# A change to a kernel

A Trainium2 kernel in raw Bass. Each change is traced through the code before it is run; then its result is given, and at the end why.

## The inputs

From the reference program:

~~~python
kernel_name = 'mk_vit_tower_cls_d1_tok_img768_r4_6aee12'
~~~

The reference program's inputs, by name, type and shape:

~~~text
x: float32 [64, 3, 224, 224]
cls_tok: float32 [1, 1, 192]
L0_tok_ln1_g: float32 [768]
L0_tok_ln1_b: float32 [768]
L0_tok_W_proj: float32 [768, 192]
L0_tok_b_proj: float32 [192]
L0_tok_ln2_g: float32 [192]
L0_tok_ln2_b: float32 [192]
L0_tok_pos_embedding: float32 [1, 197, 192]
L0_tok_cls_token: float32 [1, 1, 192]
L0_attn_qkv_w: float32 [2304, 192]
L0_attn_proj_w: float32 [192, 768]
L0_attn_proj_b: float32 [192]
L0_attn_tab_kv: float32 [30, 64]
L0_attn_tab_kh: float32 [30, 64]
L0_attn_tab_vv: float32 [30, 64]
L0_attn_tab_vh: float32 [30, 64]
L0_ffn_w_fc_sh: float32 [192, 192]
L0_ffn_w_proj_sh: float32 [192, 192]
L0_ffn_w1: float32 [8, 192, 192]
L0_ffn_w2: float32 [8, 192, 192]
L0_ffn_router_w: float32 [8, 192]
L0_ffn_balance_bias: float32 [8]
~~~

## The kernel

This version passes the check below. Parts that the changes do not touch are left out, as marked.

~~~python
import numpy as np
import concourse.bass as bass
from concourse import mybir
from contextlib import ExitStack
fp32 = mybir.dt.float32
ALU = mybir.AluOpType
ACT = mybir.ActivationFunctionType
AX = mybir.AxisListType
B, CH, IMG, PATCH = 64, 3, 224, 16
SIDE = IMG // PATCH
NTOK = SIDE * SIDE + 2
DIM = 192
# ... lines 13 to 15 left out
EXPERTS = 8
EPS = 1e-5
# ... lines 18 to 20 left out
GT = GB * NTOK
HALF = NTOK // 2
TILES = 2 * GB
PRIMED = 1
C0, C1 = 128, DIM - 128
class Steps:
    def __init__(self, eng, sem, base=0):
        self.eng, self.sem, self.base, self.n = eng, sem, base, 0
    def did(self, ins):
        ins.then_inc(self.sem, 1)
        self.n += 1
    def settle(self):
        self.eng.wait_ge(self.sem, self.base + self.n)
    def settle_apart(self, passed):
        self.settle()
        self.eng.sem_inc(passed, 1)
class Memory:
    def __init__(self, nc, ctx, stage):
        self.nc, self.ctx, self.stage = nc, ctx, stage
    def sb(self, name, shape, dt=fp32):
        return self.ctx.enter_context(self.nc.sbuf_tensor(f"{self.stage}_{name}", shape, dt))
    def bank(self, name):
        return self.ctx.enter_context(self.nc.psum_tensor(f"{self.stage}_{name}", [128, 512], fp32))
    def sem(self, name):
        return self.ctx.enter_context(self.nc.semaphore(f"{self.stage}_{name}"))
def view(ap, dims, offset=0):
    return bass.AP(tensor=ap.tensor, offset=ap.offset + offset, ap=[list(ap.ap[0])] + [list(d) for d in dims])
def make_identity(pool, nc, ident, sem):
    nc.gpsimd.memset(ident[:, :], 0.0).then_inc(sem, 1)
    pool.wait_ge(sem, 1)
    nc.gpsimd.affine_select(out=ident[:, :], in_=ident[:, :], compare_op=ALU.not_equal, fill=1.0, base=0,
                            pattern=[[-1, 128]], channel_multiplier=1).then_inc(sem, 1)
def tokens_stage(nc, x, cls_tok, ln1_g, ln1_b, w_proj, b_proj, ln2_g, ln2_b, pos, cls_token, hidden0):
    P = GB * SIDE
    KC = PDIM // 128
    XROW = PATCH * IMG
    with ExitStack() as ctx:
# ... lines 58 to 67 left out
        eps = m.sb("eps", [128, 1])
# ... lines 69 to 72 left out
        rows = m.sb("rows", [P, 2, SIDE, DIM])
# ... lines 74 to 76 left out
        t_bank = [[m.bank(f"t{v}{i}") for i in range(2)] for v in range(2)]
        y_bank = [m.bank(f"y{v}") for v in range(2)]
        pixels_in = [m.sem(f"pixels_in{s}") for s in range(2)]
        consts_in, ident_made = m.sem("consts_in"), m.sem("ident_made")
        bias_full, w_scaled = m.sem("bias_full"), m.sem("w_scaled")
        dve_step, pool_step, passed = m.sem("dve_step"), m.sem("pool_step"), m.sem("passed")
        mv1_made, sd1_made, shift1_made = m.sem("mv1_made"), m.sem("sd1_made"), m.sem("shift1_made")
        mv2_made, sd2_made, y_made = m.sem("mv2_made"), m.sem("sd2_made"), m.sem("y_made")
        normed_made, turned, patchT_made, projected = (m.sem("normed_made"), m.sem("turned"), m.sem("patchT_made"),
                                                       m.sem("projected"))
        rows_normed, rows_made = m.sem("rows_normed"), m.sem("rows_made")
        rows_out = [m.sem(f"rows_out{s}") for s in range(2)]
        b1x_made, cls_made, cls_out, posb_made = m.sem("b1x_made"), m.sem("cls_made"), m.sem("cls_out"), m.sem("posb_made")
# ... lines 90 to 92 left out
        with nc.Block() as block:
            @block.sync
            def _(sp):
                for s in (*rows_out, turned, patchT_made, y_made, rows_normed):
                    sp.sem_inc(s, PRIMED)
                def load(g, s):
                    for j in range(GB):
                        sp.dma_start(pixels[SIDE * j:SIDE * (j + 1), s, :, :],
                                     x_rows[bass.ds(g * GB + j, 1)].rearrange("a r c n -> (a r) c n")
                                     ).then_inc(pixels_in[s], 16)
                def store(g, s):
                    sp.wait_ge(rows_made, g + 1)
                    for j in range(GB):
                        sp.dma_start(hid_rows[bass.ds(g * GB + j, 1)].rearrange("a r w d -> (a r) w d"),
                                     rows[SIDE * j:SIDE * (j + 1), s, :, :]).then_inc(rows_out[s], 16)
                load(0, 0)
                load(1, 1)
                with sp.Fori(0, (GROUPS - 2) // 2) as pair:
                    gg = pair * 2
                    for s in range(2):
                        sp.wait_ge(normed_made, (gg + s + 1) * SIDE)
                        load(gg + s + 2, s)
                        store(gg + s, s)
                sp.sem_inc(pixels_in[0], 16 * GB)
                for s in range(2):
                    store(GROUPS - 2 + s, s)
                for s in range(2):
                    sp.wait_ge(rows_out[s], 16 * GB * (GROUPS // 2) + PRIMED)
            @block.scalar
            def _(act):
                act.wait_ge(b1x_made, 1)
                def deviation1(n):
                    act.wait_ge(mv1_made, n)
                    nc.scalar.activation(rstd1[:, :, :], mv1[:, :, 1:2], ACT.Sqrt, bias=eps[0:P, :]).then_inc(sd1_made, 1)
                def normalise(s, wv, t):
                    v = wv % 2
                    if wv >= 2:
                        act.wait_ge(turned, t - 1 + PRIMED)
# ... lines 131 to 134 left out
                with act.Fori(0, GROUPS // 2) as pair:
                    gg = pair * 2
                    for s in range(2):
# ... lines 138 to 140 left out
                        for wv in range(SIDE):
# ... lines 142 to 144 left out
                            act.wait_ge(turned, t + 1 + PRIMED)
# ... lines 146 to 152 left out
                        nc.scalar.activation(rstd2[:, :, :], mv2[:, :, 1:2], ACT.Sqrt, bias=eps[0:P, :]).then_inc(sd2_made, 1)
            @block.gpsimd
            def _(pool):
# ... lines 156 to 175 left out
                with pool.Fori(0, GROUPS // 2) as pair:
                    gg = pair * 2
                    for s in range(2):
                        g = gg + s
                        pool.wait_ge(rows_normed, g + 1 + PRIMED)
# ... lines 181 to 183 left out
                        nc.gpsimd.tensor_tensor(rows[:, s, :, :], rows[:, s, :, :], posb[:, :, :], ALU.add).then_inc(rows_made, 1)
                pool.wait_ge(cls_out, 16)
            @block.vector
            def _(dve):
# ... lines 188 to 222 left out
                with dve.Fori(0, GROUPS // 2) as pair:
                    gg = pair * 2
                    for s in range(2):
# ... lines 226 to 228 left out
                        dve.wait_ge(rows_normed, g + PRIMED)
                        for wv in range(SIDE + 1):
# ... lines 231 to 239 left out
                            if wv:
                                dve.wait_ge(y_made, t + 1 + PRIMED)
# ... lines 242 to 249 left out
                        dve.wait_ge(rows_out[s], gg * (8 * GB) + PRIMED)
# ... lines 251 to 257 left out
            def _(pe):
# ... lines 259 to 264 left out
                def turn(wv, t, g):
                    v = wv % 2
                    pe.wait_ge(normed_made, t + 1)
                    if wv >= 2:
                        pe.wait_ge(patchT_made, t - 1 + PRIMED)
                    else:
                        pe.wait_ge(patchT_made, g * SIDE + PRIMED)
                    for k in range(KC):
                        ins = nc.tensor.transpose(t_bank[v][k // 3][:, (k % 3) * P:(k % 3 + 1) * P],
                                                  normed[:, v, 128 * k:128 * (k + 1)], ident[0:P, 0:P])
                    ins.then_inc(turned, 1)
                def project(wv, t, g):
                    v = wv % 2
                    pe.wait_ge(patchT_made, t + 1 + PRIMED)
                    if wv >= 2:
                        pe.wait_ge(y_made, t - 1 + PRIMED)
                    else:
                        pe.wait_ge(y_made, g * SIDE + PRIMED)
# ... lines 283 to 292 left out
def attention_stage(nc, hidden0, qkv_w, proj_w, proj_b, tab_kv, tab_kh, tab_vv, tab_vh, hidden1):
# ... lines 294 to 297 left out
    HC = 396
# ... lines 299 to 301 left out
    with ExitStack() as ctx:
# ... lines 303 to 306 left out
        xT0, xT1 = m.sb("xT0", [C0, GT]), m.sb("xT1", [C1, GT])
# ... lines 308 to 326 left out
        eps = m.sb("eps", [128, 1])
        p_bank = [m.bank(f"p{i}") for i in range(2)]
        s_bank = [m.bank(f"s{i}") for i in range(2)]
        t_bank = [m.bank(f"t{i}") for i in range(2)]
        o_bank = [m.bank(f"o{i}") for i in range(2)]
        mv_made, sd_made = m.sem("mv_made"), m.sem("sd_made")
        consts_in, onehot_made, zeroed = m.sem("consts_in"), m.sem("onehot_made"), m.sem("zeroed")
        tables_in, tables_made, raw_in = m.sem("tables_in"), m.sem("tables_made"), [m.sem(f"raw_in{i}") for i in range(2)]
        hid_in, resid_made = m.sem("hid_in"), m.sem("resid_made")
        norm_made, dve_step, passed = m.sem("norm_made"), m.sem("dve_step"), m.sem("passed")
        full = [m.sem(f"full{i}") for i in range(2)]
        free = [m.sem(f"free{i}") for i in range(2)]
        prep_full, prep_free = m.sem("prep_full"), m.sem("prep_free")
        scores, peaks, exps, probs, turned, probT_made, outs, outs_used = (
            m.sem("scores"), m.sem("peaks"), m.sem("exps"), m.sem("probs"), m.sem("turned"), m.sem("probT_made"),
            m.sem("outs"), m.sem("outs_used"))
        hidden_out = m.sem("hidden_out")
# ... lines 344 to 353 left out
        def group_rhs(src, a):
            off, n, step = q_cols(a)
# ... lines 356 to 360 left out
        ROWSPAN = [(0, 57), (57, 56), (113, 56), (169, 29)]
# ... lines 362 to 381 left out
        with nc.Block() as block:
            @block.sync
            def _(sp):
                for s in (hidden_out, *free):
                    sp.sem_inc(s, PRIMED)
                sp.dma_start(hid[:, :, :], h0_tiles[:, 0:TILES, :]).then_inc(hid_in, 16)
                with sp.Fori(0, GROUPS) as g:
                    sp.wait_ge(norm_made, (g + 1) * TURN)
                    sp.wait_ge(resid_made, g + 1)
                    sp.dma_start(hid[:, :, :], h0_tiles[:, bass.ds(((g + 1) % GROUPS) * TILES, TILES), :]).then_inc(hid_in, 16)
                    for bank in range(2):
                        sp.wait_ge(free[bank], (g + 1) * G_JOBS + PRIMED)
                    sp.dma_start(h1_tiles[:, bass.ds(g * TILES, TILES), :], resid[:, :, :]).then_inc(hidden_out, 16)
                sp.wait_ge(hid_in, 16 * (GROUPS + 1))
                sp.wait_ge(hidden_out, 16 * GROUPS + PRIMED)
            @block.gpsimd
            def _(pool):
# ... lines 399 to 402 left out
                W = 1 + 15 * SIDE
                nc.gpsimd.memset(onehot[:, :], 0.0)
                nc.gpsimd.memset(rowhot[:, :], 1.0).then_inc(onehot_made, 1)
                cols = onehot[:, 1:W].rearrange("p (r c) -> p r c", c=SIDE)
                for n, (dst, pattern, base, mult, op, fill) in enumerate((
# ... lines 408 to 413 left out
                    nc.gpsimd.affine_select(out=dst, in_=dst, compare_op=op, fill=fill, base=base, pattern=pattern,
                                            channel_multiplier=mult).then_inc(onehot_made, 1)
# ... lines 416 to 441 left out
                with pool.Fori(0, GROUPS) as g:
                    pool.wait_ge(hid_in, g * 16 + 16)
                    pool.wait_ge(hidden_out, g * 16 + PRIMED)
# ... lines 445 to 447 left out
            def _(act):
                for n, (kind, t) in enumerate(prep_jobs()):
# ... lines 450 to 454 left out
                    else:
                        act.dma_start(dst[:, 0:128], proj_w[0:128, 128 * t:128 * t + 128]).then_inc(raw_in[n % 2], 16)
                        act.dma_start(dst[0:C1, 128:256], proj_w[128:DIM, 128 * t:128 * t + 128]).then_inc(raw_in[n % 2], 16)
                act.wait_ge(tables_made, 1)
                act.wait_ge(mv_made, 1)
                nc.scalar.activation(sd[:, :, :], mv[:, :, 1:2], ACT.Sqrt, bias=eps[0:HALF, :]).then_inc(sd_made, 1)
                with act.Fori(0, GROUPS) as g:
                    base = g * G_JOBS
                    def job(kind, p, j):
# ... lines 464 to 468 left out
                        if kind == "turn":
                            cols = slice(j * NTOK, (j + 1) * NTOK)
                            nc.scalar.activation(xT0[:, cols], bank[:, 0:NTOK], ACT.Copy)
                            ins = nc.scalar.activation(xT1[:, cols], bank[0:C1, NTOK:2 * NTOK], ACT.Copy)
                        elif j < 4:
                            cols = slice(j * HC, (j + 1) * HC)
# ... lines 475 to 477 left out
                        elif j < 8:
                            cols = slice((j - 4) * HC, (j - 3) * HC)
                            nc.scalar.activation(kx[0:64, s, 0, cols], bank[0:64, 0:HC], ACT.Copy)
                            ins = nc.scalar.activation(kx[64:128, s, 1, cols], bank[64:128, 0:HC], ACT.Copy)
                        elif j < 12:
                            first, n = ROWSPAN[j - 8]
# ... lines 484 to 493 left out
                    for i in range(STEPS + 2):
                        n = g * STEPS + i
                        if i < STEPS:
                            act.wait_ge(peaks, n + 1)
                            if i >= 2:
                                act.wait_ge(turned, n - 1)
# ... lines 500 to 506 left out
                        if i >= 2:
                            act.wait_ge(turned, n - 2 + 1)
# ... lines 509 to 513 left out
                    nc.scalar.activation(sd[:, :, :], mv[:, :, 1:2], ACT.Sqrt, bias=eps[0:HALF, :]).then_inc(sd_made, 1)
            @block.vector
            def _(dve):
# ... lines 517 to 538 left out
                for n, (kind, t) in enumerate(prep_jobs()):
                    dve.wait_ge(prep_full, n + 1)
                    bank = p_bank[n % 2]
                    if kind == "qkv":
                        nc.vector.tensor_copy(wT0[:, t // 6, t % 6, :], bank[:, 0:128])
                        nc.vector.tensor_copy(wT1[:, t // 6, t % 6, :], bank[0:C1, 128:256]).then_inc(prep_free, 1)
# ... lines 545 to 554 left out
                dve.wait_ge(hid_in, 16)
# ... lines 556 to 562 left out
                with dve.Fori(0, GROUPS) as g:
# ... lines 564 to 568 left out
                    for j in range(TURN):
# ... lines 570 to 574 left out
                        ins.then_inc(norm_made, 1)
                    def job(kind, p, j):
                        k, s = order[kind, p, j], p % 2
                        bank, up_to = p_bank[k % 2], base + k // 2 + 1
                        if kind == "first" and 12 <= j < 16:
                            span = COLBANKS[j - 12]
                            n = len(span)
                            if j == 12:
                                for b in range(2):
                                    dve.wait_ge(free[b], through(base, kind, p, 11, b) + PRIMED)
# ... lines 585 to 589 left out
                        elif kind == "last" and j < 4:
                            first, n = ROWSPAN[j]
# ... lines 592 to 596 left out
                        elif kind == "last" and j < 8:
                            span = COLBANKS[j - 4]
                            n = len(span)
                            if j == 4:
                                for b in range(2):
                                    dve.wait_ge(free[b], through(base, kind, p, 3, b) + PRIMED)
# ... lines 603 to 606 left out
                        elif kind == "last":
                            if p == 0:
                                dve.wait_ge(resid_made, g + 1)
                            elif j == 8:
                                for b in range(2):
                                    dve.wait_ge(free[b], through(base, kind, p - 1, 15, b) + PRIMED)
# ... lines 613 to 621 left out
                    for i in range(STEPS + 4):
# ... lines 623 to 627 left out
                        if i >= 4:
# ... lines 629 to 631 left out
                            cols = slice(b * NTOK, (b + 1) * NTOK)
                            lo, ext = (64, 32) if head else (0, 64)
# ... lines 634 to 648 left out
                        if 4 * UNIT <= i < 5 * UNIT:
                            t = i - 4 * UNIT
                            if t == 0:
                                dve.wait_ge(hid_in, (g + 2) * 16)
# ... lines 653 to 664 left out
            def _(pe):
                pe.wait_ge(onehot_made, 9)
                for n, (kind, t) in enumerate(prep_jobs()):
                    pe.wait_ge(raw_in[n % 2], 16 * sum(1 if k == "qkv" else 2 for k, _ in prep_jobs()[n % 2:n + 1:2]))
# ... lines 669 to 684 left out
                with pe.Fori(0, GROUPS) as g:
                    base = g * G_JOBS
                    def all_read(kind, p, j):
                        for b in range(2):
                            pe.wait_ge(free[b], through(base, kind, p, j, b) + PRIMED)
                    def job(kind, p, j):
                        k, s = order[kind, p, j], p % 2
                        bank = p_bank[k % 2]
                        if kind == "turn":
                            pe.wait_ge(norm_made, g * TURN + j + 1)
# ... lines 695 to 702 left out
                        pe.wait_ge(free[k % 2], base + k // 2 + PRIMED)
                        if kind == "turn":
                            for t in range(2):
                                src = norm[:, (2 * j + t) % 4, :]
                                nc.tensor.transpose(bank[:, t * HALF:(t + 1) * HALF], src[:, 0:C0], ident[0:HALF, 0:HALF])
                                ins = nc.tensor.transpose(bank[0:C1, NTOK + t * HALF:NTOK + (t + 1) * HALF], src[:, C0:DIM],
                                                          ident[0:HALF, 0:HALF])
                        elif kind == "first" and j < 8:
                            cols = slice(j % 4 * HC, (j % 4 + 1) * HC)
                            nc.tensor.matmul(bank[:, 0:HC], wT0[:, j // 4, p, :], xT0[:, cols], start=True, stop=False)
                            ins = nc.tensor.matmul(bank[:, 0:HC], wT1[:, j // 4, p, :], xT1[:, cols], start=False, stop=True)
                        elif kind == "first" and j < 12:
# ... lines 715 to 718 left out
                        elif kind == "first" and j < 16:
                            span = COLBANKS[j - 12]
                            n = len(span)
                            for i, c in enumerate(span):
                                ins = nc.tensor.matmul(view(bank[0:64, :], [[n * SIDE, GB], [1, SIDE]], i * SIDE), tq[:, 16 + 13 - c, :],
                                                       group_rhs(q2[:, :], 16 + 13 - c), start=True, stop=True)
                        elif kind == "first":
                            for t in range(4):
                                cols = slice((4 * (j - 16) + t) * HALF, (4 * (j - 16) + t + 1) * HALF)
                                out = bank[0:HALF, t * 128:(t + 1) * 128]
                                nc.tensor.matmul(out, xT0[:, cols], wT0[:, 2, p, :], start=True, stop=False)
                                ins = nc.tensor.matmul(out, xT1[:, cols], wT1[:, 2, p, :], start=False, stop=True)
# ... lines 731 to 735 left out
                        elif j < 8:
                            span = COLBANKS[j - 4]
                            n = len(span)
                            for i, c in enumerate(span):
                                ins = nc.tensor.matmul(view(bank[:, :], [[n * SIDE, GB], [1, SIDE]], i * SIDE), tv[:, 16 + 13 - c, :],
                                                       group_rhs(rx[:, s, :], 16 + 13 - c), start=True, stop=True)
                        else:
                            for t in range(2):
                                cols = slice((2 * (j - 8) + t) * HALF, (2 * (j - 8) + t + 1) * HALF)
                                ins = nc.tensor.matmul(bank[0:HALF, t * DIM:(t + 1) * DIM], oT[:, s, cols], pw[:, p, :],
# ... lines 746 to 749 left out
                    for i in range(STEPS + 3):
                        n = g * STEPS + i
                        if i < STEPS:
                            p, b, head = i // UNIT, i % UNIT // 2, i % 2
                            if i % UNIT == 0:
                                all_read("first", p, FIRST - 1)
# ... lines 756 to 764 left out
                        if 2 <= i < STEPS + 2:
# ... lines 766 to 769 left out
                            for k in range(2):
                                for h in range(2):
                                    ins = nc.tensor.transpose(
                                        t_bank[j % 2][0:HALF, k * NTOK + h * HALF:k * NTOK + (h + 1) * HALF],
                                        prob[:, j % 2, h, k * HALF:(k + 1) * HALF], ident[0:HALF, 0:HALF])
                            ins.then_inc(turned, 1)
# ... lines 776 to 782 left out
                            pe.wait_ge(probT_made, n - 3 + 1)
                            if i >= 5:
                                pe.wait_ge(outs_used, n - 4)
                            for k in range(2):
                                ins = nc.tensor.matmul(o_bank[j % 2][0:M, 0:NTOK], vx[:, p % 2, 2 * b + k, v0:v0 + M],
                                                       probT[:, j % 2, k * NTOK:(k + 1) * NTOK],
                                                       start=(k == 0), stop=(k == 1))
                            ins.then_inc(outs, 1)
                    for j in closing:
                        job(*j)
def experts_stage(nc, hidden1, w_fc_sh, w_proj_sh, w1, w2, router_w, balance_bias, out):
    TB = 3
    BT = TB * 128
    BLOCKS = B * NTOK // BT
# ... lines 797 to 827 stand in the diff
        h_tiles = hidden1.rearrange("b n d -> (b n) d").rearrange("(t p) d -> p t d", p=128)
        o_tiles = out.rearrange("b n d -> (b n) d").rearrange("(t p) d -> p t d", p=128)
        DOWNS = [(EXPERTS, [(12, 0, 128), (13, 0, 64)])]
# ... lines 831 to 840 stand in the diff
                def store(it, s):
                    sp.wait_ge(summed, (it + 1) * TB * MLPS + PRIMED)
# ... lines 843 to 880 stand in the diff
                        pool.wait_ge(relu_made[n % 2], it * (HT // 2) + n // 2 + 1 + PRIMED)
                        nc.gpsimd.tensor_tensor(hidden[0:rows, j, :], relu[0:rows, n % 4, :], relu[0:rows, n % 4, :], ALU.mult
# ... lines 883 to 913 stand in the diff
                    st.did(ins)
                    st.settle_apart(passed)
                    for t in range(TB):
                        ins = nc.vector.bn_aggr(mv[:, t, :], stat[:, t, :])
                    ins.then_inc(mv_made, 1)
# ... lines 919 to 930 stand in the diff
                    def wide(ap):
                        return view(ap, [[1, TB], [0, EXPERTS]])
                    def const(ap):
                        return view(ap, [[0, TB], [1, EXPERTS]])
                    dve.wait_ge(expo_made, it + 1)
                    step(nc.vector.tensor_scalar(expo[:, :, :], expo[:, :, :], 1.0, None, ALU.add))
                    step(nc.vector.reciprocal(sc[:, :, :], expo[:, :, :]))
                    step(nc.vector.tensor_tensor(sb_[:, :, :], sc[:, :, :], const(bb[:, :]), ALU.add))
                    cur = sb_
                    for pick in (first, second):
                        step(nc.vector.tensor_reduce(top[:, :, 0], cur[:, :, :], AX.X, ALU.max))
                        step(nc.vector.tensor_tensor(eq[:, :, :], cur[:, :, :], wide(top[:, :, 0]), ALU.is_equal))
                        step(nc.vector.tensor_tensor(eq[:, :, :], eq[:, :, :], const(ranks[:, :]), ALU.mult))
                        step(nc.vector.tensor_reduce(top[:, :, 0], eq[:, :, :], AX.X, ALU.max))
                        step(nc.vector.tensor_tensor(pick[:, :, :], eq[:, :, :], wide(top[:, :, 0]), ALU.is_equal))
                        if pick is first:
                            step(nc.vector.scalar_tensor_tensor(left[:, :, :], first[:, :, :], -1e30, sb_[:, :, :], ALU.mult, ALU.add))
                            cur = left
                    step(nc.vector.tensor_tensor(eq[:, :, :], first[:, :, :], second[:, :, :], ALU.add))
                    step(nc.vector.tensor_tensor(weight[:, :, :], eq[:, :, :], sc[:, :, :], ALU.mult))
# ... lines 951 to 1060 stand in the diff
    hidden1 = nc.dram_tensor("hidden1", [B, NTOK, DIM], fp32, kind="Internal").ap()
    tokens_stage(nc, x, cls_tok, ln1_g, ln1_b, w_proj, b_proj, ln2_g, ln2_b, pos, cls_token, hidden0)
    attention_stage(nc, hidden0, qkv_w, proj_w, proj_b, tab_kv, tab_kh, tab_vv, tab_vh, hidden1)
    experts_stage(nc, hidden1, w_fc_sh, w_proj_sh, w1, w2, router_w, balance_bias, out)
_INS = ['x', 'cls_tok', 'L0_tok_ln1_g', 'L0_tok_ln1_b', 'L0_tok_W_proj', 'L0_tok_b_proj', 'L0_tok_ln2_g',
        'L0_tok_ln2_b', 'L0_tok_pos_embedding', 'L0_tok_cls_token', 'L0_attn_qkv_w', 'L0_attn_proj_w',
        'L0_attn_proj_b', 'L0_attn_tab_kv', 'L0_attn_tab_kh', 'L0_attn_tab_vv', 'L0_attn_tab_vh',
        'L0_ffn_w_fc_sh', 'L0_ffn_w_proj_sh', 'L0_ffn_w1', 'L0_ffn_w2', 'L0_ffn_router_w', 'L0_ffn_balance_bias']
def kernel(**inputs):
    import concourse.bacc as bacc
    from concourse.bass_utils import run_bass_kernel_spmd
    nc = bacc.Bacc("TRN2", target_bir_lowering=False, num_devices=1)
    arrays, args = {}, []
    for name in _INS:
        a = np.ascontiguousarray(inputs[name])
# ... lines 1076 to 1081 left out
~~~

## The check

Each version is built for the chip and then run in the instruction-level simulator with its race detector on. The run must end, and the outputs must be finite and agree with the reference within bounds. A version can fail by a data race, a semaphore race, a deadlock, NaN or inf, wrong values, a read of memory that it has not written, or a refusal by the build. The simulator fills memory that was never written with NaN and refuses most reads of bytes that still belong to an earlier tile. The race detector takes semaphore waits and drains, with what follows from them, as order. Queue order serves between TensorE's matmuls and transposes, except in the row-tile case below; on another engine it does not order a compute instruction's write after an earlier compute instruction's read, whatever the distance. It also counts as data races, when nothing orders them, two engines on one PSUM bank and 32-partition quadrant, reads included; two matmuls from different row tiles of one tiling mode into one bank and quadrant; and two Pool instructions in which different Q7 cores both read or both write the same 16 partitions, the cores being counted from each operand's start partition. A wait on an engine's compute instruction covers its earlier compute instructions. Most reads of SBUF or PSUM bytes last written under another tensor's name are refused, padding included.

## Change 1, to the kernel above

~~~diff
--- before.py
+++ after.py
@@ -797,31 +797,36 @@
     MLPS = EXPERTS + 1
     HID = MLPS * DIM
     HT = (HID + 127) // 128
+    fp32r = mybir.dt.float32r
     with ExitStack() as ctx:
         m = Memory(nc, ctx, "ffn")
         hid = m.sb("hid", [128, 2, TB, DIM])
         norm = m.sb("norm", [128, TB, DIM])
         acc = m.sb("acc", [128, 2, TB, DIM])
-        xT0, xT1 = m.sb("xT0", [C0, 2, BT]), m.sb("xT1", [C1, 2, BT])
-        up0, up1 = m.sb("up0", [C0, HID]), m.sb("up1", [C1, HID])
+        x0h, x0l = m.sb("x0h", [C0, BT], fp32r), m.sb("x0l", [C0, BT], fp32r)
+        x1 = m.sb("x1", [128, BT], fp32r)
+        raw0, raw1 = m.sb("raw0", [C0, HID + EXPERTS]), m.sb("raw1", [C1, HID + EXPERTS])
+        w0h, w0l = m.sb("w0h", [C0, HID + EXPERTS], fp32r), m.sb("w0l", [C0, HID + EXPERTS], fp32r)
+        w1h, w1l = m.sb("w1h", [128, HID + EXPERTS], fp32r), m.sb("w1l", [128, HID + EXPERTS], fp32r)
         down = m.sb("down", [128, HT, DIM])
         hidden = m.sb("hidden", [128, HT, BT])
         relu = m.sb("relu", [128, 4, BT])
-        rw0, rw1 = m.sb("rw0", [C0, EXPERTS]), m.sb("rw1", [C1, EXPERTS])
         bb, ranks = m.sb("bb", [128, EXPERTS]), m.sb("ranks", [128, EXPERTS])
         ident = m.sb("ident", [128, 128])
         stat, mv, sd = m.sb("stat", [128, TB, 6]), m.sb("mv", [128, TB, 2]), m.sb("sd", [128, TB, 1])
         eps = m.sb("eps", [128, 1])
         mv_made, sd_made = m.sem("mv_made"), m.sem("sd_made")
-        expo, sc, sb_, eq, first, left, second, weight, gate = (m.sb(n, [128, TB, EXPERTS]) for n in (
-            "expo", "score", "biased", "eq", "first", "left", "second", "weight", "gate"))
+        expo, sc, sb_, eq, first, left, second, weight = (m.sb(n, [128, TB, EXPERTS]) for n in (
+            "expo", "score", "biased", "eq", "first", "left", "second", "weight"))
+        gate = m.sb("gate", [128, 2, TB, EXPERTS])
         top = m.sb("top", [128, TB, 1])
         t_bank = [m.bank(f"t{i}") for i in range(2)]
         h_bank = [m.bank(f"h{i}") for i in range(2)]
         y_bank = [m.bank(f"y{i}") for i in range(3)]
         r_bank = m.bank("r")
-        w_in, ranks_made, hid_in = m.sem("w_in"), m.sem("ranks_made"), [m.sem(f"hid_in{i}") for i in range(2)]
-        norm_made, turned, xT_made, dve_step = m.sem("norm_made"), m.sem("turned"), m.sem("xT_made"), m.sem("dve_step")
+        w_in, router_in, w_made, ranks_made, hid_in = m.sem("w_in"), m.sem("router_in"), m.sem("w_made"), m.sem("ranks_made"), [m.sem(f"hid_in{i}") for i in range(2)]
+        norm_made, turned, high_made, xT_made, dve_step = (m.sem("norm_made"), m.sem("turned"), m.sem("high_made"),
+                                                           m.sem("xT_made"), m.sem("dve_step"))
         routed, expo_made, passed = m.sem("routed"), m.sem("expo_made"), m.sem("passed")
         up_done, relu_made, squared = m.sem("up_done"), [m.sem(f"relu_made{i}") for i in range(2)], m.sem("squared")
         down_done, summed, acc_out = m.sem("down_done"), m.sem("summed"), [m.sem(f"acc_out{i}") for i in range(2)]
@@ -831,10 +836,12 @@
         for i in range(EXPERTS // 2):
             DOWNS += [(2 * i, [(3 * i, 0, 128), (3 * i + 1, 0, 64)]), (2 * i + 1, [(3 * i + 2, 0, 128), (3 * i + 1, 64, 64)])]
         UPS = [12, 13] + list(range(12))
+        AFTER = [[0, 1], [], [2, 3, 4], [], [5, 6, 7], [], [8, 9, 10], [], [11, 12, 13]]
+        WEIGHTS = 8
         with nc.Block() as block:
             @block.sync
             def _(sp):
-                for s in (down_done, turned, *acc_out, xT_made, *relu_made, summed):
+                for s in (*acc_out, *relu_made, summed):
                     sp.sem_inc(s, PRIMED)
                 def load(it, s):
                     sp.dma_start(hid[:, s, :, :], h_tiles[:, bass.ds(it * TB, TB), :]).then_inc(hid_in[s], 16)
@@ -843,38 +850,37 @@
                     sp.dma_start(o_tiles[:, bass.ds(it * TB, TB), :], acc[:, s, :, :]).then_inc(acc_out[s], 16)
                 load(0, 0)
                 load(1, 1)
-                with sp.Fori(0, (BLOCKS - 3) // 2) as pair:
-                    ii = pair * 2
+                sp.dma_start(raw0[:, 0:EXPERTS * DIM].rearrange("c (e h) -> c e h", e=EXPERTS),
+                             w1[:, 0:C0, :].rearrange("e c h -> c e h")).then_inc(w_in, 16)
+                sp.dma_start(raw1[:, 0:EXPERTS * DIM].rearrange("c (e h) -> c e h", e=EXPERTS),
+                             w1[:, C0:DIM, :].rearrange("e c h -> c e h")).then_inc(w_in, 16)
+                sp.dma_start(raw0[:, EXPERTS * DIM:HID], w_fc_sh[0:C0, :]).then_inc(w_in, 16)
+                sp.dma_start(raw1[:, EXPERTS * DIM:HID], w_fc_sh[C0:DIM, :]).then_inc(w_in, 16)
+                sp.dma_start(down[:, 0:12, :], w2.rearrange("e h d -> (e h) d").rearrange("(t p) d -> p t d", p=128)).then_inc(w_in, 16)
+                sp.dma_start(down[:, 12, :], w_proj_sh[0:128, :]).then_inc(w_in, 16)
+                sp.dma_start(down[0:64, 13, :], w_proj_sh[128:DIM, :]).then_inc(w_in, 16)
+                sp.dma_start(bb[:, :], bass.AP(tensor=balance_bias.tensor, offset=balance_bias.offset,
+                                               ap=[[0, 128], [1, EXPERTS]])).then_inc(w_in, 16)
+                with sp.Fori(0, BLOCKS // 2) as pair:
                     for s in range(2):
-                        store(ii + s, s)
-                        load(ii + s + 2, s)
-                store(BLOCKS - 3, 0)
-                load(BLOCKS - 1, 0)
-                store(BLOCKS - 2, 1)
+                        it = pair * 2 + s
+                        sp.wait_ge(summed, it * TB * MLPS + TB + PRIMED)
+                        load((it + 2) % BLOCKS, s)
+                        store(it, s)
                 store(BLOCKS - 1, 0)
+                sp.wait_ge(hid_in[0], 16 * (BLOCKS // 2 + 1))
+                sp.wait_ge(hid_in[1], 16 * (BLOCKS // 2 + 1))
                 sp.wait_ge(acc_out[0], 16 * (BLOCKS // 2 + 1) + PRIMED)
                 sp.wait_ge(acc_out[1], 16 * (BLOCKS // 2) + PRIMED)
             @block.gpsimd
             def _(pool):
+                with nc.allow_non_contiguous_dma(reason="a small weight, transposed"):
+                    pool.dma_start(raw0[:, HID:], router_w[:, 0:C0].rearrange("e c -> c e")).then_inc(router_in, 16)
+                    pool.dma_start(raw1[:, HID:], router_w[:, C0:DIM].rearrange("e c -> c e")).then_inc(router_in, 16)
                 make_identity(pool, nc, ident, ranks_made)
                 nc.gpsimd.iota(ranks[:, :], [[-1, EXPERTS]], base=EXPERTS, channel_multiplier=0,
                                allow_small_or_imprecise_dtypes=True).then_inc(ranks_made, 1)
-                for e in range(EXPERTS):
-                    pool.dma_start(up0[:, e * DIM:(e + 1) * DIM], w1[e, 0:C0, :]).then_inc(w_in, 16)
-                    pool.dma_start(up1[:, e * DIM:(e + 1) * DIM], w1[e, C0:DIM, :]).then_inc(w_in, 16)
-                pool.dma_start(up0[:, EXPERTS * DIM:], w_fc_sh[0:C0, :]).then_inc(w_in, 16)
-                pool.dma_start(up1[:, EXPERTS * DIM:], w_fc_sh[C0:DIM, :]).then_inc(w_in, 16)
-                pool.dma_start(down[:, 0:12, :], w2.rearrange("e h d -> (e h) d").rearrange("(t p) d -> p t d", p=128)).then_inc(w_in, 16)
-                pool.dma_start(down[:, 12, :], w_proj_sh[0:128, :]).then_inc(w_in, 16)
-                pool.dma_start(down[0:64, 13, :], w_proj_sh[128:DIM, :]).then_inc(w_in, 16)
-                with nc.allow_non_contiguous_dma(reason="a small weight, transposed"):
-                    pool.dma_start(rw0[:, :], router_w[:, 0:C0].rearrange("e c -> c e")).then_inc(w_in, 16)
-                    pool.dma_start(rw1[:, :], router_w[:, C0:DIM].rearrange("e c -> c e")).then_inc(w_in, 16)
-                pool.dma_start(bb[:, :], bass.AP(tensor=balance_bias.tensor, offset=balance_bias.offset,
-                                                 ap=[[0, 128], [1, EXPERTS]])).then_inc(w_in, 16)
-                pool.wait_ge(w_in, 16 * (2 * MLPS + 6))
                 with pool.Fori(0, BLOCKS) as it:
-                    pool.wait_ge(down_done, it * TB * MLPS + PRIMED)
                     for n in range(HT):
                         j = UPS[n]
                         rows = 64 if j == 13 else 128
@@ -883,31 +889,39 @@
                                                 ).then_inc(squared, 1)
             @block.scalar
             def _(act):
-                def turn_copy(k, s):
+                def deviation(k):
                     act.wait_ge(mv_made, k + 1)
                     nc.scalar.activation(sd[:, :, :], mv[:, :, 1:2], ACT.Sqrt, bias=eps[:, :]).then_inc(sd_made, 1)
-                    act.wait_ge(turned, k + 1 + PRIMED)
-                    nc.scalar.activation(xT0[:, s, :], t_bank[0][:, 0:BT], ACT.Copy)
-                    nc.scalar.activation(xT1[:, s, :], t_bank[1][0:C1, 0:BT], ACT.Copy).then_inc(xT_made, 1)
-                def body(it, s, last=False):
-                    act.wait_ge(routed, it + 1)
+                def high(k):
+                    act.wait_ge(turned, k + 1)
+                    nc.scalar.activation(x0h[:, :], t_bank[0][:, 0:BT], ACT.Copy)
+                    nc.scalar.activation(x1[0:C1, :], t_bank[1][0:C1, 0:BT], ACT.Copy).then_inc(high_made, 1)
+                def exponentials(k):
+                    act.wait_ge(routed, k + 1)
                     nc.scalar.activation(expo[:, :, :], r_bank[:, 0:TB * EXPERTS].rearrange("p (t e) -> p t e", t=TB),
                                          ACT.Exp, scale=-1.0).then_inc(expo_made, 1)
-                    for n in range(HT // 2):
-                        act.wait_ge(up_done, it * HT + 2 * n + 1)
-                        if n >= 2:
-                            act.wait_ge(squared, it * HT + 2 * n - 3)
-                        nc.scalar.activation(relu[:, 2 * n % 4, :], h_bank[0][:, 0:BT], ACT.Relu).then_inc(relu_made[0], 1)
-                    if not last:
-                        turn_copy(it + 1, 1 - s)
-                turn_copy(0, 0)
-                with act.Fori(0, (BLOCKS - 1) // 2) as pair:
-                    ii = pair * 2
-                    body(ii, 0)
-                    body(ii + 1, 1)
-                body(BLOCKS - 1, 0, last=True)
+                def relus(k, numbers):
+                    for n in numbers:
+                        if n % 2 == 0:
+                            act.wait_ge(up_done, k * HT + n + 1)
+                            if n >= 4:
+                                act.wait_ge(squared, k * HT + n - 3)
+                            nc.scalar.activation(relu[:, n % 4, :], h_bank[0][:, 0:BT], ACT.Relu).then_inc(relu_made[0], 1)
+                act.wait_ge(w_made, 1)
+                deviation(0)
+                high(0)
+                exponentials(0)
+                relus(0, range(HT))
+                deviation(1)
+                with act.Fori(0, BLOCKS - 1) as it:
+                    high(it + 1)
+                    exponentials(it + 1)
+                    for numbers in AFTER:
+                        relus(it + 1, numbers)
+                    deviation(it + 2)
             @block.vector
             def _(dve):
+                nc.vector.memset(eps[:, :], EPS).then_inc(w_made, 1)
                 def layernorm(k, s, st):
                     for t in range(TB):
                         ins = nc.vector.bn_stats(stat[:, t, :], hid[:, s, t, :])
@@ -919,12 +933,16 @@
                     dve.wait_ge(sd_made, k + 1)
                     st.did(nc.vector.reciprocal(sd[:, :, :], sd[:, :, :]))
                     st.settle()
-                    dve.wait_ge(turned, k + PRIMED)
                     for t in range(TB):
                         ins = nc.vector.tensor_scalar(norm[:, t, :], hid[:, s, t, :], mv[:, t, 0:1], sd[:, t, :],
                                                       ALU.subtract, ALU.mult)
                     ins.then_inc(norm_made, 1)
-                def route(it, st):
+                def low(k):
+                    dve.wait_ge(high_made, k + 1)
+                    nc.vector.tensor_tensor(x0l[:, :], t_bank[0][:, 0:BT], x0h[:, :].bitcast(fp32), ALU.subtract)
+                    nc.vector.tensor_tensor(x1[C1:128, :], t_bank[1][0:C1, 0:BT], x1[0:C1, :].bitcast(fp32), ALU.subtract
+                                            ).then_inc(xT_made, 1)
+                def route(it, s, st):
                     def step(ins):
                         st.did(ins)
                         st.settle()
@@ -951,110 +969,122 @@
                     step(nc.vector.reduce_sum(top[:, :, 0], weight[:, :, :], AX.X))
                     step(nc.vector.tensor_scalar(top[:, :, :], top[:, :, :], 1e-20, None, ALU.add))
                     step(nc.vector.reciprocal(top[:, :, :], top[:, :, :]))
-                    step(nc.vector.tensor_tensor(gate[:, :, :], weight[:, :, :], wide(top[:, :, 0]), ALU.mult))
-                R = 20
-                KI = 2 + R
-                def relus(it):
-                    for n in range(HT // 2):
-                        rows = 64 if UPS[2 * n + 1] == 13 else 128
-                        dve.wait_ge(up_done, it * HT + 2 * n + 2)
-                        if n >= 2:
-                            dve.wait_ge(squared, it * HT + 2 * n - 2)
-                        nc.vector.tensor_scalar(relu[0:rows, (2 * n + 1) % 4, :], h_bank[1][0:rows, 0:BT], 0.0, None, ALU.max
-                                                ).then_inc(relu_made[1], 1)
+                    step(nc.vector.tensor_tensor(gate[:, s, :, :], weight[:, :, :], wide(top[:, :, 0]), ALU.mult))
+                def relus(k, numbers):
+                    for n in numbers:
+                        if n % 2:
+                            rows = 64 if UPS[n] == 13 else 128
+                            dve.wait_ge(up_done, k * HT + n + 1)
+                            if n >= 4:
+                                dve.wait_ge(squared, k * HT + n - 3)
+                            nc.vector.tensor_scalar(relu[0:rows, n % 4, :], h_bank[1][0:rows, 0:BT], 0.0, None, ALU.max
+                                                    ).then_inc(relu_made[1], 1)
                 def sums(it, s, k):
                     e = DOWNS[k][0]
                     for t in range(TB):
                         n = it * TB * MLPS + k * TB + t
-                        dve.wait_ge(down_done, n + 1 + PRIMED)
+                        dve.wait_ge(down_done, n + 1)
                         y = y_bank[t][:, 0:DIM]
                         if k == 0:
                             nc.vector.tensor_tensor(acc[:, s, t, :], y, hid[:, s, t, :], ALU.add).then_inc(summed, 1)
                         else:
                             if t == 0:
                                 dve.wait_ge(summed, it * TB * MLPS + k * TB + PRIMED)
-                            nc.vector.scalar_tensor_tensor(acc[:, s, t, :], y, gate[:, t, e:e + 1], acc[:, s, t, :],
+                            nc.vector.scalar_tensor_tensor(acc[:, s, t, :], y, gate[:, s, t, e:e + 1], acc[:, s, t, :],
                                                            ALU.mult, ALU.add).then_inc(summed, 1)
-                def body(it, s, stores, next_loaded):
-                    st = Steps(dve, dve_step, 2 + it * KI)
-                    route(it, st)
-                    relus(it)
-                    dve.wait_ge(acc_out[s], stores + PRIMED)
-                    for k in range(3):
-                        sums(it, s, k)
-                    if next_loaded is not None:
-                        dve.wait_ge(hid_in[1 - s], next_loaded)
-                        layernorm(it + 1, 1 - s, st)
-                        assert st.n == KI, st.n
-                    for k in range(3, MLPS):
-                        sums(it, s, k)
-                dve.wait_ge(w_in, 16 * (2 * MLPS + 6))
+                dve.wait_ge(hid_in[0], 16)
+                first_steps = Steps(dve, dve_step, 0)
+                layernorm(0, 0, first_steps)
+                dve.wait_ge(w_in, 16 * WEIGHTS)
+                dve.wait_ge(router_in, 32)
+                nc.vector.tensor_copy(w0h[:, :], raw0[:, :])
+                for lo in (0, C1):
+                    ins = nc.vector.tensor_copy(w1h[lo:lo + C1, :], raw1[:, :])
+                ins.then_inc(w_made, 1)
+                dve.wait_ge(w_made, 2)
+                nc.vector.tensor_tensor(w0l[:, :], raw0[:, :], w0h[:, :].bitcast(fp32), ALU.subtract)
+                for lo in (0, C1):
+                    ins = nc.vector.tensor_tensor(w1l[lo:lo + C1, :], raw1[:, :], w1h[0:C1, :].bitcast(fp32), ALU.subtract)
+                ins.then_inc(w_made, 1)
+                low(0)
                 dve.wait_ge(ranks_made, 3)
-                nc.vector.memset(eps[:, :], EPS)
-                dve.wait_ge(hid_in[0], 16)
-                layernorm(0, 0, Steps(dve, dve_step, 0))
-                with dve.Fori(0, (BLOCKS - 1) // 2) as pair:
-                    ii = pair * 2
+                route(0, 0, first_steps)
+                relus(0, range(HT))
+                dve.wait_ge(hid_in[1], 16)
+                layernorm(1, 1, first_steps)
+                K_BODY = first_steps.n - 2
+                with dve.Fori(0, BLOCKS // 2) as pair:
                     for s in range(2):
-                        body(ii + s, s, ii * 8, ii * 8 + 16 * (s + 1))
-                body(BLOCKS - 1, 0, 16 * (BLOCKS // 2), None)
+                        it = pair * 2 + s
+                        st = Steps(dve, dve_step, first_steps.n + it * K_BODY)
+                        low(it + 1)
+                        dve.wait_ge(acc_out[s], pair * 16 + PRIMED)
+                        for k in range(MLPS):
+                            sums(it, s, k)
+                            relus(it + 1, AFTER[k])
+                            if k == 3:
+                                route(it + 1, 1 - s, st)
+                            if k == 6:
+                                dve.wait_ge(hid_in[s], pair * 16 + 32)
+                                layernorm(it + 2, s, st)
+                        assert st.n == K_BODY, (st.n, K_BODY)
+                dve.wait_ge(acc_out[0], 16 * (BLOCKS // 2) + PRIMED)
+                for k in range(MLPS):
+                    sums(BLOCKS - 1, 0, k)
             @block.tensor
             def _(pe):
                 def turn(k):
                     pe.wait_ge(norm_made, k + 1)
-                    pe.wait_ge(xT_made, k + PRIMED)
                     for t in range(TB):
                         cols = slice(t * 128, (t + 1) * 128)
                         nc.tensor.transpose(t_bank[0][:, cols], norm[:, t, 0:C0], ident[:, :])
                         ins = nc.tensor.transpose(t_bank[1][0:C1, cols], norm[:, t, C0:DIM], ident[:, :])
                     ins.then_inc(turned, 1)
-                def up(it, s, n):
-                    j = UPS[n]
-                    rows = 64 if j == 13 else 128
-                    if n % 2 == 0:
-                        pe.wait_ge(relu_made[0], it * (HT // 2) + n // 2 + PRIMED)
-                    else:
-                        pe.wait_ge(relu_made[1], it * (HT // 2) + n // 2 + PRIMED)
-                    o = h_bank[n % 2][0:rows, 0:BT]
-                    nc.tensor.matmul(o, up0[:, 128 * j:128 * j + rows], xT0[:, s, :], start=True, stop=False)
-                    nc.tensor.matmul(o, up1[:, 128 * j:128 * j + rows], xT1[:, s, :], start=False, stop=True).then_inc(up_done, 1)
+                def route(k):
+                    pe.wait_ge(xT_made, k + 1)
+                    for t in range(TB):
+                        cols, wc = slice(t * 128, (t + 1) * 128), slice(HID, HID + EXPERTS)
+                        o = r_bank[:, t * EXPERTS:(t + 1) * EXPERTS]
+                        parts = ((x0h, w0h), (x0l, w0h), (x0h, w0l), (x0l, w0l), (x1, w1h), (x1, w1l))
+                        for i, (a, b) in enumerate(parts):
+                            ins = nc.tensor.matmul(o, a[:, cols], b[:, wc], start=(i == 0), stop=(i == len(parts) - 1))
+                    ins.then_inc(routed, 1)
+                def ups(k, numbers):
+                    for n in numbers:
+                        j = UPS[n]
+                        rows = 64 if j == 13 else 128
+                        wc = slice(128 * j, 128 * j + rows)
+                        pe.wait_ge(relu_made[n % 2], k * (HT // 2) + n // 2 + PRIMED)
+                        o = h_bank[n % 2][0:rows, 0:BT]
+                        parts = ((w0h, x0h), (w0h, x0l), (w0l, x0h), (w1h, x1), (w1l, x1))
+                        for i, (a, b) in enumerate(parts):
+                            ins = nc.tensor.matmul(o, a[:, wc], b[:, :], start=(i == 0), stop=(i == len(parts) - 1))
+                        ins.then_inc(up_done, 1)
                 def down_(it, k):
+                    parts = DOWNS[k][1]
+                    pe.wait_ge(squared, it * HT + max(UPS.index(j) for j, _, _ in parts) + 1)
                     for t in range(TB):
                         n = it * TB * MLPS + k * TB + t
-                        if k:
-                            pe.wait_ge(summed, n - TB + 1 + PRIMED)
-                        else:
-                            pe.wait_ge(summed, it * TB * MLPS + PRIMED)
-                        parts = DOWNS[k][1]
+                        pe.wait_ge(summed, (n - TB + 1 if k else it * TB * MLPS) + PRIMED)
                         for i, (j, r0, rows) in enumerate(parts):
                             ins = nc.tensor.matmul(y_bank[t][:, 0:DIM], hidden[r0:r0 + rows, j, t * 128:(t + 1) * 128],
                                                    down[r0:r0 + rows, j, :], start=(i == 0), stop=(i == len(parts) - 1))
                         ins.then_inc(down_done, 1)
-                def body(it, s, last=False):
-                    pe.wait_ge(xT_made, it + 1 + PRIMED)
-                    for t in range(TB):
-                        cols = slice(t * 128, (t + 1) * 128)
-                        o = r_bank[:, t * EXPERTS:(t + 1) * EXPERTS]
-                        nc.tensor.matmul(o, xT0[:, s, cols], rw0[:, :], start=True, stop=False)
-                        ins = nc.tensor.matmul(o, xT1[:, s, cols], rw1[:, :], start=False, stop=True)
-                    ins.then_inc(routed, 1)
-                    for n in range(HT):
-                        up(it, s, n)
-                    pe.wait_ge(squared, (it + 1) * HT)
-                    for k in range(3):
-                        down_(it, k)
-                    if not last:
-                        turn(it + 1)
-                    for k in range(3, MLPS):
-                        down_(it, k)
-                pe.wait_ge(w_in, 16 * (2 * MLPS + 6))
                 pe.wait_ge(ranks_made, 2)
                 turn(0)
-                with pe.Fori(0, (BLOCKS - 1) // 2) as pair:
-                    ii = pair * 2
-                    body(ii, 0)
-                    body(ii + 1, 1)
-                body(BLOCKS - 1, 0, last=True)
+                pe.wait_ge(w_made, 3)
+                route(0)
+                ups(0, range(HT))
+                with pe.Fori(0, BLOCKS - 1) as it:
+                    turn(it + 1)
+                    down_(it, 0)
+                    route(it + 1)
+                    ups(it + 1, AFTER[0])
+                    for k in range(1, MLPS):
+                        down_(it, k)
+                        ups(it + 1, AFTER[k])
+                for k in range(MLPS):
+                    down_(BLOCKS - 1, k)
 def vit_tower(nc, x, cls_tok, ln1_g, ln1_b, w_proj, b_proj, ln2_g, ln2_b, pos, cls_token, qkv_w, proj_w, proj_b,
               tab_kv, tab_kh, tab_vv, tab_vh, w_fc_sh, w_proj_sh, w1, w2, router_w, balance_bias, out):
     hidden0 = nc.dram_tensor("hidden0", [B, NTOK, DIM], fp32, kind="Internal").ap()
~~~

### Trace

1. Hunks in order.
   - Allocations: `xT0/xT1`, `up0/up1`, `rw0/rw1` give way to `x0h`, `x0l`, `x1`, `raw0/raw1`, `w0h/w0l`, `w1h/w1l`. `gate` gets two slots. New semaphores are `router_in`, `w_made`, `high_made`.
   - Constants: `AFTER`, `WEIGHTS = 8`. Priming stays on `acc_out`, `relu_made`, `summed` only.
   - SP: weight DMAs, and one loop that loads after `summed`, then stores.
   - Pool: router DMAs. The `w_in` and `down_done` waits are removed.
   - ACT: `deviation`, `high`, `exponentials`, `relus`, and a loop over `AFTER`.
   - DVE: `low`, weight splitting, the `turned` wait removed, and `route` and `layernorm` placed inside the `sums` loop.
   - PE: split matmuls, with ups interleaved between downs. The `squared >= (it+1)*HT` wait is removed.

2. Constants. BLOCKS = 64·198/384 = 33, HT = 14, MLPS = 9, TB = 3. `first_steps.n` = 2 + 20 + 2 = 24 and K_BODY = 22, which equals route's 20 plus layernorm's 2. The assertion holds.

3. Are the operands legal and the algebra right? `x1` holds the high part in rows 0-63 and the low part in rows 64-127. `w1h` and `w1l` repeat the same 64 rows twice, so `(w1h,x1)` and `(w1l,x1)` give all four products. The ups leave out low times low for the first 128 rows, which is tiny. `low` has one PSUM input and one SBUF input, and its output starts at partition 64. Each output fits one bank. The six weight buffers take 6·6944 = 41,664 bytes, and the stage stays far below 208 KiB.

4. Who writes the weights before they are read? DVE waits `w_in` 128 and `router_in` 32, both full totals, and then splits. `w_made` 2 orders the high copies before the subtractions. PE waits `w_made` 3, which also covers `down`. `eps` is covered by ACT's `w_made` 1.

5. SP loop. At it=0 it waits `summed` 0+3+1 = 4, so the k=0 sums have read `hid[0]`; block 2 then loads. At it=31 it loads block 0 into slot 1. Each `hid_in` ends at 16·17, as the closing waits ask. Store 0 waits `summed` 28. The counts are consistent.

6. Is the removed `turned` wait in layernorm covered? `layernorm(it+2)` follows `low(it+1)`, which waits `high_made` it+2. ACT raised that after `turned` it+2, so `norm` has been read. `turn(it+1)` rewrites `t_bank` after `norm_made` it+2, and `layernorm(it+1)` lies after `low(it)`. `x0h` is rewritten after `turned`, which PE reaches behind its older ups. These close.

7. Relu slots across a block boundary. With HT = 14, block 1's n=0 writes slot 0, last read by Pool for block 0's n=12, so it needs `squared` 13. The line is `if n >= 4: act.wait_ge(squared, ...)`, so n=0 does not wait. Other routes: ACT last waited 9 (n=12), DVE 10 (n=13), and PE's `down_(0, 0)` waits `squared` 2. `turned`, `xT_made` and `routed` carry no more than 10. The removed `squared >= (it+1)*HT` wait used to cover this. Nothing in the new waits orders ACT's write after Pool's read. Slot 1 has the same gap: DVE n=1 against Pool n=13, which needs 14. In time, turn, high, low and route lie between, so Pool has probably finished, but the printed waits do not guarantee it.

8. Hidden tiles. Pool's `down_done` wait is gone. `AFTER[0] = [0, 1]` follows `down_(it,0)`, which reads j=12 and 13. `AFTER[2] = [2,3,4]` (j=0,1,2) follows downs 1 and 2, and the pattern continues. PE order and `up_done` → `relu_made` → Pool protect the rewrite.

9. Can all engines get through loop trip it=0? Starting state: ACT has done deviations 0 and 1, so `sd_made` = 2. DVE has layernormed blocks 0 and 1.
   - PE: `turn(1)`, `down_(0,0)`, `route(1)`, ups 0 and 1, then down 1, down 2, ups 2-4, and so on.
   - DVE: `low(1)`, sums k=0..3, `route(1, 1)`, sums 4 and 5, sums 6, relu 9.
   - ACT: `high(1)`, `exponentials(1)`, relus 0, 2, 4, 6, 8, 10 as the ups arrive.
   
   Route at k=3 needs `expo_made` 2, which ACT gave earlier, so it passes.

10. DVE at k=6 then enters `layernorm(it + 2, s, st)`. It waits `hid_in[0]` 32, which SP supplies. It raises `mv_made` to 3 and then executes `dve.wait_ge(sd_made, k + 1)` with k=2, so it needs `sd_made` 3.

11. Who gives `sd_made` 3? Only ACT's `deviation(it + 2)`, and that stands after the whole `for numbers in AFTER` loop. Before it, ACT must do relu n=12, from `AFTER[8] = [11, 12, 13]`. That relu waits `up_done` 14+12+1 = 27.

12. Who gives `up_done` 27? PE's `ups(1, AFTER[8])`, issued after `down_(0, 8)`. Down 7 (n=21) waits `summed` 21-3+1+1 = 20, which passes. Down 8 with t=0 has n=24 and waits 24-3+1+1 = 23. After sums k=6, `summed` is 21 + 1 = 22. The 23rd comes from `sums(0, 0, 7)`, which DVE issues only after layernorm(2).

13. The cycle: DVE waits for ACT's deviation(2), ACT waits for PE's up 12, PE waits for DVE's sum of k=7, and DVE is held inside layernorm(2). Could another increment fill a count? `summed` is raised only by DVE besides the single priming. `sd_made` comes only from `deviation`, and `up_done` only from PE. All three counts are exact, so no schedule escapes. SP is also left in `store(0,0)` at `summed` 28. Pool waits for relu 11.

14. Does the prologue avoid the same knot? `layernorm(1)` needs `sd_made` 2. ACT's deviation(1) follows `relus(0, range(HT))`, and those need PE's prologue ups, Pool's squares and DVE's own earlier relus. It passes, so the stop comes in the first loop trip.

15. Weighing. Two faults stand: the unordered reuse of relu slots 0 and 1 at the start of block 1, and the circular wait at k=6 of the first trip. The race comes earlier in the stream, yet likely timings leave Pool finished. The circular wait is certain on every schedule, and no run can end. The forecast is a hang, with a data race report as the alternative.

Verdict before the run: it deadlocks (chance of passing: 2 in 100).

### Result

The version failed with a data race.

~~~text
RaceCondition: Single-core race (core 0)
WRITE(ffn_relu) without proper synchronization with prior op READ(ffn_relu) which is Pool instruction #105, but this WRITE is only synchronized with Pool instructions through #102.
Prior Instruction I-7908 :  PL TensorTensor wait:S[ffn_relu_made0]>=R[Pool_tmp_7905] out=[dt.float32@ffn_hidden_set+3840:[[5376, 128], [1, 384]]] in=[dt.float32@ffn_relu_set:[[1536, 128], [1, 384]], dt.float32@ffn_relu_set:[[1536, 128], [1, 384]]] op=AluOpType.mult  update:S[ffn_squared]++1
Current Instruction I-7963 : ACT Activation wait:S[ffn_up_done]>=R[Activation_tmp_7960] out=[dt.float32@ffn_relu_set:[[1536, 128], [1, 384]]] in=[dt.float32@ffn_h0_set:[[512, 128], [1, 384]], 0, 1, 0] func=ActivationFunctionType.Relu  update:S[ffn_relu_made0]++1
~~~

## Trying a fix

Step 7 found this: the message's ACT write is block 1's n=0; Pool #105 is block 0's n=12, and #102 is n=9. Both relu engines need `squared` at `(it + 1) * HT` in their loops. The knot of steps 10 to 13 is cut too, by moving `deviation`.

~~~diff
--- before.py
+++ after.py
@@ -917,7 +917,9 @@
                     high(it + 1)
                     exponentials(it + 1)
-                    for numbers in AFTER:
+                    act.wait_ge(squared, (it + 1) * HT)
+                    for k, numbers in enumerate(AFTER):
                         relus(it + 1, numbers)
-                    deviation(it + 2)
+                        if k == 6:
+                            deviation(it + 2)
             @block.vector
             def _(dve):
@@ -1019,4 +1021,5 @@
                         st = Steps(dve, dve_step, first_steps.n + it * K_BODY)
                         low(it + 1)
+                        dve.wait_ge(squared, (it + 1) * HT)
                         dve.wait_ge(acc_out[s], pair * 16 + PRIMED)
                         for k in range(MLPS):
~~~

Pool can finish block `it` on relus already issued, so both new waits resolve, and they cover all four slots. ACT now reaches `deviation(it + 2)` after relu 10, which needs only sums through k=5, so DVE leaves layernorm and issues sums 7. Counts stay unchanged: `sd_made` still rises once a trip. The remaining risk is numeric, in the fp32r high and low split, or an order fault that no run has reached yet. Chance of passing: 84 in 100.

The patched version passed the check.

The pass confirms that the new `squared` waits and the moved `deviation(it + 2)` together suffice, not each alone; the patched version was not run on a chip. The patch cures both faults. "Both relu engines need `squared` at `(it + 1) * HT`" is false for ACT, whose n=0 needs one less. DVE's wait stands ahead of `sums(it, s, 0)`, giving up overlap of those sums with Pool's last squares.

## Why change 1 failed

The deciding rule is the check's: a write after another engine's read must be ordered after it by waits or drains, directly or through other engines. Before the change, PE's `pe.wait_ge(squared, (it + 1) * HT)`, placed ahead of the downs, held back the next block's ups and so its relus.

The knot has its own rule: a wait must not depend on work that its own engine issues only later. `deviation(it + 2)` needs no relu of `AFTER[8]`, so it can stand before them.

The Trainium skill's architecture overview calls unsynchronised access by independent engines a real hazard, so a chip could square overwritten data, depending on timing (not run).

The trace in hindsight. Step 15 is wrong in its ranking. Step 7 had the right pair and the inherited count of 10, yet step 15 set it aside because likely timings leave Pool finished. The detector takes waits, not elapsed time, as order. The race also comes first: block 1's n=0 relu is in `AFTER[0]`, while the hang needs k=6 of the same trip.

Step 7 also stopped at slots 0 and 1. Block 1's n=2 and n=3 need `squared` 11 and 12, while `down_(0, 2)` waits only for 5 and the inherited count is 10. They were exposed too.

The circular wait of steps 10 to 13 recounts correctly (`summed` 22 against 23, `sd_made` 3, `up_done` 27), but the failing run stopped before it. The patched version does not have it: `if k == 6:` puts `deviation(it + 2)` before `AFTER[8]`.

To carry over. When a block-wide wait is removed to interleave blocks, recompute the reuse wait of every ring slot across the block boundary, including the first tiles of each block, which an `n >= 4` guard skips. Where a race and a hang both stand, check first whether both accesses of the race can run before the stuck waits hold their engines, and leave likely timing aside, since the detector ignores it.
